# A change to a kernel

A Trainium2 kernel in raw Bass. Each change is traced through the code before it is run; then its result is given, and at the end why.

## The inputs

The reference program's inputs, by name, type and shape:

~~~text
L0_attn_hidden_states: float32 [2, 512, 256]
L0_attn_in_proj_w: float32 [1024, 256]
L0_attn_conv_w: float32 [512, 4]
L0_attn_conv_b: float32 [512]
L0_attn_x_proj_w: float32 [160, 512]
L0_attn_dt_proj_w: float32 [512, 128]
L0_attn_dt_proj_b: float32 [512]
L0_attn_A_log: float32 [512, 16]
L0_attn_D: float32 [512]
L0_attn_out_proj_w: float32 [256, 512]
L0_ffn_gate_w: float32 [64, 256]
L0_ffn_w13: float32 [64, 256, 256]
L0_ffn_w2: float32 [64, 256, 128]
~~~

## The kernel

This version passes the check below. Parts that the changes do not touch are left out, as marked.

~~~python
from contextlib import ExitStack
import concourse.bass as bass
from concourse import mybir
F32 = mybir.dt.float32
BF16 = mybir.dt.bfloat16
I32 = mybir.dt.int32
U32 = mybir.dt.uint32
ALU = mybir.AluOpType
ACT = mybir.ActivationFunctionType
AX = mybir.AxisListType
P = 128
B, L, DM = 2, 512, 256
DI, NS, DC, R = 512, 16, 4, 128
E, K, INTER = 64, 8, 128
T = B * L
NT = T // P
KD = DM // P
DT = DI // P
G = B * DT
UNITS = G * NS
TILES = T * K // P + E
WGU = KD * 2 * INTER
WCOL = WGU + DM
PAIRS = TILES // 2
LAG = 4
EPS = 1e-5
C = 2
CW, CB, DTB, DSKIP, ALOG, NPAR = 0, DC, DC + 1, DC + 2, DC + 3, DC + 3 + NS
assert UNITS == P and TILES == 128 and NT == G and L == 512 and DM == 2 * P and 2 * INTER == DM
def program(nc, x, w_in, par, w_x, w_dt, w_out, w_gate, w_moe, out, bc_dram, slot_x, slot_y):
    with ExitStack() as ctx:
        def sb(name, shape, dt=F32):
            return ctx.enter_context(nc.sbuf_tensor(name, shape, dt))
        def sem(name):
            return ctx.enter_context(nc.semaphore(name))
        x_sb = sb("x_sb", [P, NT, DM])
        xw = sb("xw", [P, 2, KD * T])
        xpad = sb("xpad", [P, B, DT, L + DC - 1])
        u = sb("u", [P, B, DT, L])
        dt_sb = sb("dt_sb", [P, G, L])
        dtu = sb("dtu", [P, G, L])
# ... lines 42 to 59 left out
        tau = sb("tau", [E, TILES])
# ... lines 61 to 73 left out
        m8 = sb("m8", [P, NT, K])
        k8 = sb("k8", [P, NT, K])
        c8 = sb("c8", [P, NT, K])
        slot = sb("slot", [P, NT * K], U32)
        slot_r = sb("slot_r", [P, NT * K], U32)
        half = sb("half", [P, 2, NT * K], U32)
        place = sb("place", [P, 2, NT * K], U32)
        n_tile = sb("n_tile", [E, 1])
        n_junk = sb("n_junk", [E, 8])
        base = sb("base", [E, 1])
        upto = sb("upto", [E, 1])
        tile_e = sb("tile_e", [1, TILES], I32)
        pair_e = sb("pair_e", [1, PAIRS], I32)
        xg = sb("xg", [P, 2, 2, DM])
        th = sb("th", [P, 2 * INTER])
        gt = sb("gt", [P, 2 * INTER])
        hp = sb("hp", [P, L])
        PS = [ctx.enter_context(nc.psum_tensor(f"bank{i}", [P, 512], F32)) for i in range(8)]
        xT = xw[:, 0].rearrange("p (k t) -> p k t", k=KD)
        win = xw[:, 1].rearrange("p (k e) -> p k e", k=KD)
        zeros = bc[:, 0:2].rearrange("p a b l -> p (a b l)")
        wflat = wring[0:E].rearrange("p a b -> p (a b)")
        cum, cmp = wflat[:, 0:T], wflat[:, T:T + TILES]
        bcs = dbu
        dtr = hc
# ... lines 99 to 105 left out
        ysb = x_sb[:, 4:8].rearrange("p (a b) d -> p a b d", a=2)
        hps = [hp[:], mask[:].rearrange("p t e -> p (t e)")]
        w_all = wring[:].rearrange("p a b -> p (a b)")
        diag = w_all[:, 0:2 * K * P].rearrange("p (k q) -> p k q", k=2 * K)
        whole = [w_all[:, i * L:(i + 1) * L] for i in range(6)]
        sp_e = [dA[:, 0], dA[:, 1]] + whole
        hc_first = whole + [wdt[:], xg[:, 0].rearrange("p j d -> p (j d)"), xg[:, 1].rearrange("p j d -> p (j d)"),
                            wx[:].rearrange("p t n -> p (t n)")[:, 0:L]] + [
            f[:].rearrange("p t e -> p (t e)") for f in (mask, prob, key)] + [hp[:], hc[:, 0], hc[:, 1]]
        hc_end = [hc[:, 0], hc[:, 1], xg[:, 0].rearrange("p j d -> p (j d)"), xg[:, 1].rearrange("p j d -> p (j d)")] + [
            f[:].rearrange("p t e -> p (t e)") for f in (prob, mask, key)] + [whole[4]]
        u_g = u[:].rearrange("p b d l -> p (b d) l")
        rows = [xw[:, 0].rearrange("p (k d) -> p k d", k=K),
                xw[:, 1].rearrange("p (k d) -> p k d", k=K),
                dt_sb[:, 0:DT].rearrange("p g l -> p (g l)").rearrange("p (k d) -> p k d", k=K),
                dtu[:, 0:DT].rearrange("p g l -> p (g l)").rearrange("p (k d) -> p k d", k=K)]
        room = xw[:].rearrange("p a b -> p (a b)")
        w_buf = [room[:, i * WCOL:(i + 1) * WCOL] for i in range(4)] + [wring[:, i] for i in range(4)]
        x_buf = [xg[:].rearrange("p a j d -> p (a j) d"), room[:, 4 * WCOL:4 * WCOL + 4 * DM].rearrange("p (j d) -> p j d", j=4)]
        Y_ACC, ROW, H, XT, GU, YT = PS[0], [PS[1], PS[2]], PS[3], PS[4], [PS[5], PS[6]], PS[7]
        def dA_light(n):
            return ROW[n % 2][:] if n % NS else dA[:, 0]
        OUT = [PS[i][:, 0:DM] for i in (4, 5, 6, 7, 1, 2, 4, 5)]
        ld_x, ld_x1, ld_gate, ld_in, ld_par, ld_wx, ld_wdt, ld_wout = map(
            sem, "ld_x ld_x1 ld_gate ld_in ld_par ld_wx ld_wdt ld_wout".split())
        consts, zset = sem("consts"), sem("zset")
        zeroed = sem("zeroed")
        ln, sd_ready = sem("ln"), sem("sd_ready")
        xt_ps, xt_ready = sem("xt_ps"), sem("xt_ready")
        pe_r, rt, ac_r = sem("pe_r"), sem("rt"), sem("ac_r")
        paired, ids = sem("paired"), sem("ids")
        in_ps, in_ready, in_tap = sem("in_ps"), sem("in_ready"), sem("in_tap")
        conv = [sem(f"conv{d}") for d in range(DT)]
        u_ready = sem("u_ready")
        bc_ps, bc_row, bc_st = map(sem, "bc_ps bc_row bc_st".split())
        bc_ld = [sem(f"bc_ld{q}") for q in range(NS // 4)]
        split, picked = sem("split"), sem("picked")
        row_ps = [sem("row_ps0"), sem("row_ps1")]
        row_ok = [sem("row_ok0"), sem("row_ok1")]
        dr_ps, dr_ready = sem("dr_ps"), sem("dr_ready")
        dt_ps, dt_abs, dt_max = sem("dt_ps"), sem("dt_abs"), sem("dt_max")
        sp_x, sp_s, sp_c, sp_ln, sp_v, a_exp, small = map(sem, "sp_x sp_s sp_c sp_ln sp_v a_exp small".split())
        scat, ld_res = sem("scat"), sem("ld_res")
# ... lines 149 to 152 left out
        y_st = [sem("y_st0"), sem("y_st1")]
        t_ok, xc_ok, gu_ok, th_ok, gt_ok, hh_ok, ye_ok, yc_ok = map(
            sem, "t_ok xc_ok gu_ok th_ok gt_ok hh_ok ye_ok yc_ok".split())
        tick = sem("tick")
        g_ld = [sem(f"g_ld{i}") for i in range(4)]
        z_ps, z_ok, c8_eq, c8_pr, c8_ok = map(sem, "z_ps z_ok c8_eq c8_pr c8_ok".split())
        dg_ok, cb_ok, cb_out, o_ps, fin, o_st = map(sem, "dg_ok cb_ok cb_out o_ps fin o_st".split())
# ... lines 160 to 164 left out
        CONSTS = 6
        RT_SUB, RT_PROB, RT_MAX, RT_REP, RT_MASK = 2, 5, 5 + NT, 5 + 2 * NT, 6 + 2 * NT
        RT_CUM0, RT_CUM, RT_NT, RT_BASE, RT_UPTO, RT_POS, RT_CMP, RT_KEY = range(RT_MASK + 1, RT_MASK + 9)
        RT_K8 = RT_KEY + NT
        RT_SLOT, RT_SLOT1, RT_TILE = RT_K8 + 1, RT_K8 + 2, RT_K8 + 3
        SP_STEPS = 3
        G1, GH, G2, G3 = 1, DT - 1, G - 2, G - 1
        QG = NS // 2
        RING, PART = 8, 4
        LIGHT = 3 * QG // 2
        V_HEAVY, V_LAST = (GH - G1) * LIGHT, (GH - G1) * LIGHT + 2 * QG
        assert V_LAST + (G2 - GH - 1) * LIGHT == PAIRS
        ZERO_DMAS = 16
        Z_BANK = [PS[i] for i in (0, 1, 2, 3, 1, 2, 4, 5)]
        PROJ = {9: (4, 0), 11: (4, 1), 13: (5, 0), 15: (5, 1), 17: (6, 0), 19: (6, 1), 21: (7, 0), 23: (7, 1),
                25: (6, 2), 27: (7, 2), 29: (4, 2), 30: (5, 2)}
        block = ctx.enter_context(nc.Block())
        def at(t, i):
            return t[:, bass.ds(i, 1)].rearrange("p a l -> p (a l)")
        @block.sync
        def _(sp):
            sp.dma_start(x_sb[:, 0:NT // 2], x_t[:, 0:NT // 2]).then_inc(ld_x, 16)
            sp.dma_start(x_sb[:, NT // 2:NT], x_t[:, NT // 2:NT]).then_inc(ld_x1, 16)
            sp.dma_start(wgate[:], w_gate.rearrange("(k p) e -> p k e", p=P)).then_inc(ld_gate, 16)
            sp.dma_start(win, w_in.rearrange("(k p) e -> p k e", p=P)).then_inc(ld_in, 16)
            sp.dma_start(pars[:], par.rearrange("(t p) n -> p t n", p=P)).then_inc(ld_par, 16)
# ... lines 191 to 203 left out
            for q in range(NS // 4):
                for c in range(2):
                    sp.dma_start(bc[:, 4 * q:4 * q + 4, c], bc_v[c, 4 * q:4 * q + 4].partition_broadcast(P)).then_inc(bc_ld[q], 16)
            sp.wait_ge(ids, 1)
            for j in range(2):
                sp.sem_inc(y_st[j], 16)
            for j in (6, 7):
                sp.sem_inc(w_ld[j], 16)
            def load_w(p, i):
                both = sp.value_load(pair_e[0:1, bass.ds(p, 1)], min_val=0, max_val=E * E - 1)
                for j, e in enumerate((both & (E - 1), (both >> 6).with_bounds(min_val=0, max_val=E - 1))):
                    sp.dma_start(w_buf[2 * i + j], w_moe[bass.ds(e, 1)].rearrange("a p n -> p (a n)")).then_inc(w_ld[2 * i + j], 16)
            def load_x(o, i):
                sp.dma_start(x_buf[i], slot_x_t[bass.ds(o, 1)].rearrange("a p j d -> p (a j) d")).then_inc(xg_ld[i], 16)
            def store_y(o, j):
                sp.dma_start(slot_y_t[bass.ds(o, 1), j].rearrange("a p j d -> p (a j) d"), ysb[:, j]).then_inc(y_st[j], 16)
            sp.wait_ge(z_ps, G)
            for i in range(2):
                load_w(i, i)
            sp.wait_ge(scat, 16 * NT * K)
            sp.wait_ge(acc_ok, 3 * PART + C)
            for i in range(2):
                load_x(i, i)
            def steps(O, last=False):
                for i in range(4):
                    p = 4 * O + i
                    if not last and i % 2:
                        sp.wait_ge(t_ok, p + 1)
                        load_x(2 * O + i // 2 + 2, i // 2)
                    if not last or i < 2:
                        sp.wait_ge(ye_ok, p + 1 + C)
                        load_w(p + 2, (i + 2) % 4)
                    sp.wait_ge(yc_ok, p + 1 + C)
                    store_y(2 * O + i // 2, i % 2)
            with sp.Fori(0, PAIRS // 4 - 1) as O:
                steps(O)
            steps(PAIRS // 4 - 1, last=True)
            for j in range(2):
                sp.wait_ge(yc_ok, PAIRS + j + 1 + C)
                store_y(PAIRS // 2, j)
            sp.wait_ge(gu_ok, PAIRS + 1 + C)
            for j in range(2):
                sp.wait_ge(y_st[j], 16 * (PAIRS // 2 + 1) + 16)
            sp.dma_start(x_sb[:], x_t).then_inc(ld_res, 16)
            for t in range(NT):
                if t < NT - 1:
                    sp.wait_ge(cb_out, t + 1)
                else:
                    sp.wait_ge(fin, K + 1)
                sp.dma_start(out_t[:, t], x_sb[:, t]).then_inc(o_st, 16)
            sp.wait_ge(o_st, 16 * NT)
        @block.gpsimd
        def _(pool):
            nc.gpsimd.memset(zeros, 0.0).then_inc(zset, 1)
            nc.gpsimd.memset(ones[:], 1.0).then_inc(consts, 1)
            nc.gpsimd.memset(xpad[:, :, :, 0:DC - 1], 0.0).then_inc(consts, 1)
            nc.gpsimd.iota(thr[:], [[P, 8]], base=0, channel_multiplier=0,
                           allow_small_or_imprecise_dtypes=True).then_inc(consts, 1)
            nc.gpsimd.iota(tau[:], [[1, TILES]], base=0, channel_multiplier=0,
                           allow_small_or_imprecise_dtypes=True).then_inc(consts, 1)
            pool.wait_ge(consts, 4)
            nc.gpsimd.affine_select(out=ident[:], in_=ones[:], compare_op=ALU.is_equal, fill=0.0, base=0,
                                    pattern=[[-1, P]], channel_multiplier=1).then_inc(consts, 1)
            nc.gpsimd.affine_select(out=tri[:], in_=ones[0:E, 0:E], compare_op=ALU.is_gt, fill=0.0, base=0,
                                    pattern=[[1, E]], channel_multiplier=-1).then_inc(consts, 1)
            pool.wait_ge(consts, CONSTS)
            pool.wait_ge(rt, RT_SLOT)
            pool.wait_ge(zeroed, 16 * ZERO_DMAS)
            for t in range(NT):
                for k in range(K):
                    pool.indirect_dma_start(
                        slot_x, bass.IndirectOffsetOnAxis(ap=slot[:, t * K + k:t * K + k + 1], axis=0),
                        x_sb[:, t, :], None).then_inc(scat, 16)
            def spread_u(g, n, j):
                pool.wait_ge(scan_ok, g * NS + n + C - 1)
                pool.sem_inc(tick, 1)
                nc.gpsimd.tensor_tensor(dbu[:, j], at(dtu, g), bc[:, bass.ds(n, 1), 0].rearrange(
                    "p a l -> p (a l)"), ALU.mult).then_inc(dbu_ok, 1)
            def add_pair(r, j):
                pool.wait_ge(hc_ok, G1 * NS + 2 * r + 2 + C)
                pool.wait_ge(acc_ok, G1 * NS + 2 * r - 2 + C)
                nc.gpsimd.tensor_tensor(hps[j], hc[:, 0], hc[:, 1], ALU.add).then_inc(hp_ok, 1)
            def pairs(g, q):
                for i in range(2):
                    for j in range(2):
                        spread_u(g, 4 * q + 2 * i + j, j)
                    add_pair((g - G1) * QG + 2 * q + i - 1, 1 - i)
            with pool.Fori(G1, DT) as g:
                with pool.Fori(0, QG // 2) as q:
                    pairs(g, q)
            pool.wait_ge(row_ok[0], NS + 1)
            with pool.Fori(DT, G2) as g:
                with pool.Fori(0, QG // 2) as q:
                    pairs(g, q)
            add_pair((G2 - G1) * QG - 1, 1)
            for j in range(2):
                pool.wait_ge(y_st[j], 16 * (PAIRS // 2 + 1) + 16)
            pool.wait_ge(z_ps, G)
            pool.wait_ge(dA_ok, DT * NS)
            pool.wait_ge(dbu_ok, (DT - 1) * NS)
            pool.wait_ge(dbv_ok, NS)
            for t in range(NT):
                if t >= 4:
                    pool.wait_ge(cb_ok, K * (t - 2))
                for k in range(K):
                    pool.indirect_dma_start(
                        rows[t % 4][:, k, :], None, slot_y,
                        bass.IndirectOffsetOnAxis(ap=slot_r[:, t * K + k:t * K + k + 1], axis=0)).then_inc(g_ld[t % 4], 16)
        @block.vector
        def _(dve):
            def conv_block(d):
                dve.wait_ge(in_ready, 2 * d + 2)
                dve.wait_ge(in_tap, 2 * d + 2)
                for j in range(DC - 1):
                    if j:
                        dve.wait_ge(conv[d], j)
                    nc.vector.scalar_tensor_tensor(u[:, :, d], xpad[:, :, d, j:j + L], pars[:, d, CW + j:CW + j + 1],
                                                   u[:, :, d], ALU.mult, ALU.add).then_inc(conv[d], 1)
            for t in range(NT):
                if t % (NT // 2) == 0:
                    dve.wait_ge([ld_x, ld_x1][t // (NT // 2)], 16)
                nc.vector.bn_stats(stats[:, t], x_sb[:, t]).then_inc(ln, 1)
            dve.wait_ge(ln, NT)
            for t in range(NT):
                nc.vector.bn_aggr(mv[:, t], stats[:, t]).then_inc(ln, 1)
            dve.wait_ge(ln, 2 * NT)
            nc.vector.tensor_scalar(ve[:], mv[:, :, 1], EPS, None, ALU.add).then_inc(ln, 1)
            dve.wait_ge(sd_ready, 1)
            nc.vector.reciprocal(rstd[:], sd[:]).then_inc(ln, 1)
            dve.wait_ge(ln, 2 * NT + 2)
            for t in range(NT):
                nc.vector.tensor_scalar(x_sb[:, t], x_sb[:, t], mv[:, t, 0:1], rstd[:, t:t + 1],
                                        ALU.subtract, ALU.mult).then_inc(ln, 1)
            for h in range(2):
                dve.wait_ge(xt_ps, 2 * h + 1)
# ... lines 339 to 344 left out
            dve.wait_ge(ac_r, 1)
            nc.vector.tensor_reduce(sm[:], prob[:], AX.X, ALU.add).then_inc(rt, 1)
            dve.wait_ge(rt, 3)
            nc.vector.reciprocal(rs[:], sm[:]).then_inc(rt, 1)
            dve.wait_ge(rt, 4)
            nc.vector.tensor_tensor(prob[:], prob[:], rs[:].unsqueeze(2).broadcast_to([P, NT, E]), ALU.mult).then_inc(rt, 1)
            dve.wait_ge(rt, RT_PROB)
            for t in range(NT):
# ... lines 353 to 356 left out
            dve.wait_ge(rt, RT_REP)
            nc.vector.tensor_scalar(mask[:], mask[:], 0.0, None, ALU.is_lt).then_inc(rt, 1)
            dve.wait_ge(ld_par, 16)
            dve.wait_ge(consts, CONSTS)
# ... lines 361 to 363 left out
            zrow = zeros[0:E, 0:512]
            nc.vector.tensor_tensor_scan(cum[:, 0:512], zrow, PS[5][0:E, :], 0.0, ALU.add, ALU.add).then_inc(rt, 1)
            dve.wait_ge(rt, RT_CUM0)
            nc.vector.tensor_tensor_scan(cum[:, 512:1024], zrow, PS[6][0:E, :], cum[:, 511:512], ALU.add, ALU.add).then_inc(rt, 1)
            dve.wait_ge(rt, RT_CUM)
            nc.vector.tensor_scalar(n_junk[:], thr[:], cum[:, T - 1:T], None, ALU.is_lt, ALU.add,
                                    accum_out=n_tile[:]).then_inc(rt, 1)
            dve.wait_ge(pe_r, 3)
            nc.vector.tensor_scalar(base[:], PS[4][0:E, 0:1], float(P), None, ALU.mult).then_inc(rt, 1)
            dve.wait_ge(rt, RT_NT)
            nc.vector.tensor_tensor(upto[:], PS[4][0:E, 0:1], n_tile[:], ALU.add).then_inc(rt, 1)
            dve.wait_ge(rt, RT_BASE)
            nc.vector.tensor_scalar(cum, cum, base[:], None, ALU.add).then_inc(rt, 1)
            dve.wait_ge(rt, RT_UPTO)
            nc.vector.tensor_scalar(cmp, tau[:], upto[:], None, ALU.is_ge).then_inc(rt, 1)
            dve.wait_ge(pe_r, 4)
            nc.vector.tensor_tensor(key[:].rearrange("p t e -> p (t e)"), mask[:].rearrange("p t e -> p (t e)"),
                                    PS[7][:], ALU.mult).then_inc(rt, 1)
            dve.wait_ge(rt, RT_KEY)
            for t in range(NT):
# ... lines 384 to 387 left out
            for i, first in enumerate((-1.0, float(LAG * P - 1))):
                nc.vector.tensor_scalar(both[i], k8f, first, None, ALU.add).then_inc(paired, 1)
            for i in range(2):
                dve.wait_ge(paired, 2 if i == 0 else 4)
                nc.vector.tensor_scalar(half[:, i], both[i], 7, 3, ALU.logical_shift_right, ALU.bitwise_and).then_inc(paired, 1)
                nc.vector.tensor_scalar(place[:, i], both[i], P - 1, 2, ALU.bitwise_and, ALU.logical_shift_left).then_inc(paired, 1)
            for i in range(2):
                dve.wait_ge(paired, 6 + i)
                nc.vector.tensor_scalar(both[i], both[i], 9, 9, ALU.logical_shift_right, ALU.logical_shift_left).then_inc(paired, 1)
            for i in range(2):
                dve.wait_ge(paired, 8 + i)
                nc.vector.tensor_tensor(half[:, i], half[:, i], place[:, i], ALU.bitwise_or).then_inc(paired, 1)
            for i in range(2):
                dve.wait_ge(paired, 9 + i)
                nc.vector.tensor_tensor(both[i], both[i], half[:, i], ALU.bitwise_or).then_inc(rt, 1)
            dve.wait_ge(pe_r, 5)
            nc.vector.tensor_scalar(tile_e[:], PS[4][0:1, P:P + TILES], float(E - 1), None, ALU.min).then_inc(rt, 1)
            of_pair = tile_e[:].rearrange("a (p j) -> a p j", j=2)
            dve.wait_ge(rt, RT_TILE)
            nc.vector.scalar_tensor_tensor(pair_e[:], of_pair[:, :, 1], float(E), of_pair[:, :, 0], ALU.mult, ALU.add).then_inc(ids, 1)
            for d in range(1, DT):
                conv_block(d)
            nc.vector.tensor_tensor(pick[:], ident[0:3 * 2 * NS, 0:2 * NS], ident[0:3 * 2 * NS, 2 * NS:2 * 2 * NS], ALU.add).then_inc(picked, 1)
            def pick_key(t):
                nc.vector.tensor_tensor(picks, key[:, t:t + 2].unsqueeze(2).broadcast_to([P, 2, K, E]),
                                        k8[:, t:t + 2].unsqueeze(3).broadcast_to([P, 2, K, E]), ALU.is_equal).then_inc(c8_eq, 1)
            def pick_prob(t):
                dve.wait_ge(c8_eq, t // 2 + 1)
                nc.vector.tensor_tensor(picks, picks, prob[:, t:t + 2].unsqueeze(2).broadcast_to([P, 2, K, E]),
                                        ALU.mult).then_inc(c8_pr, 1)
            def weigh(t):
                dve.wait_ge(c8_pr, t // 2 + 1)
                nc.vector.tensor_reduce(c8[:, t:t + 2], picks, AX.X, ALU.add).then_inc(c8_ok, 1)
            for t in (0, 2, 4):
                if t:
# ... lines 423 to 427 left out
            for b in range(B):
                nc.vector.tensor_scalar(a_neg[:, b * DT:(b + 1) * DT], a_pos[:], -1.0, None, ALU.mult).then_inc(small, 1)
                nc.vector.tensor_copy(d_col[:, b * DT:(b + 1) * DT], pars[:, :, DSKIP:DSKIP + 1]).then_inc(small, 1)
            nc.vector.tensor_scalar(dtb2[:], pars[:, :, DTB:DTB + 1], 2.0, None, ALU.mult).then_inc(small, 1)
            dve.wait_ge(small, 5)
            dve.wait_ge(picked, 1)
            nc.vector.tensor_tensor(pick[:], pick[:], ident[0:3 * 2 * NS, 2 * 2 * NS:3 * 2 * NS], ALU.add).then_inc(picked, 1)
            dve.wait_ge(split, 1)
            nc.vector.tensor_tensor(rest[0:3 * 2 * NS], PS[3][0:3 * 2 * NS, :], parts[:], ALU.subtract).then_inc(split, 1)
            dve.wait_ge(split, 2)
            for i in range(1, 3):
                lo = slice(i * 2 * NS, (i + 1) * 2 * NS)
                nc.vector.tensor_copy(parts[lo], rest[lo]).then_inc(split, 1)
            dve.wait_ge(split, 4)
            nc.vector.tensor_tensor(parts[lo], rest[lo], parts[lo], ALU.subtract).then_inc(split, 1)
            def over_zero(g):
                dve.wait_ge(dt_abs, g + 1)
                nc.vector.tensor_scalar(dt_sb[:, g], PS[4 + g % 4][:], dtb2[:, g % DT], 0.0, ALU.add, ALU.max).then_inc(dt_max, 1)
            def plus_one(g):
                dve.wait_ge(sp_x, g + 1)
                nc.vector.tensor_scalar(sp_l[:, g], sp_e[g], 1.0, None, ALU.add).then_inc(sp_s, 1)
            def rounded(g):
                dve.wait_ge(sp_s, g + 1)
                nc.vector.scalar_tensor_tensor(sp_e[g], sp_l[:, g], -1.0, sp_e[g], ALU.add, ALU.subtract).then_inc(sp_c, 1)
            def softplus(g):
                dve.wait_ge(sp_ln, g + 1)
                nc.vector.tensor_tensor(sp_l[:, g], sp_l[:, g], sp_e[g], ALU.subtract).then_inc(sp_v, 1)
                dve.wait_ge(sp_v, SP_STEPS * g + 1)
                nc.vector.tensor_tensor(dt_sb[:, g], dt_sb[:, g], sp_l[:, g], ALU.add).then_inc(sp_v, 1)
                dve.wait_ge(sp_v, SP_STEPS * g + 2)
                nc.vector.tensor_tensor(dtu[:, g], dt_sb[:, g], u_g[:, g], ALU.mult).then_inc(sp_v, 1)
            for g in range(G):
                over_zero(g)
# ... lines 461 to 481 left out
            def spread_u(g, n, j):
                dve.wait_ge(scan_ok, g * NS + n + C - 1)
                nc.vector.tensor_tensor(dbu[:, j], at(dtu, g), bc[:, bass.ds(n, 1), 0].rearrange("p a l -> p (a l)"),
                                        ALU.mult).then_inc(dbv_ok, 1)
            def scan(g, n, j, fall=None):
                s = g * NS + n
                dve.wait_ge(dA_ok, s + 1)
                dve.wait_ge(hc_ok, s + C)
                nc.vector.tensor_tensor_scan(H[:], dA[:, j] if fall is None else fall, dbu[:, j], 0.0, ALU.mult, ALU.add).then_inc(scan_ok, 1)
            def times_c(g, n, j, ring=None):
                s = g * NS + n
                dve.wait_ge(scan_ok, s + C + 1)
                nc.vector.tensor_tensor(ring[n % len(ring)] if ring else hc[:, j], H[:], bc[:, bass.ds(n, 1), 1].rearrange("p a l -> p (a l)"),
                                        ALU.mult).then_inc(hc_ok, 1)
            def finish_group(g):
                dve.wait_ge(acc_ok, (g + 1) * NS + C)
                nc.vector.scalar_tensor_tensor(at(u_g, g), at(u_g, g), at(d_col, g), Y_ACC[:], ALU.mult, ALU.add).then_inc(y_out, 1)
                dve.wait_ge(y_out, g + 2)
                nc.vector.tensor_tensor(at(u_g, g), at(u_g, g), at(z_sb, g), ALU.mult).then_inc(yz_ok, 1)
            def hidden(p, i):
                bank = GU[1 - i]
                dve.wait_ge(th_ok, p + 1)
                nc.vector.scalar_tensor_tensor(gt[:], th[:], 1.0, bank[:, 0:2 * INTER], ALU.add, ALU.mult).then_inc(gt_ok, 1)
                dve.wait_ge(ye_ok, p + C)
                dve.wait_ge(gt_ok, p + 1)
                nc.vector.scalar_tensor_tensor(hh[:, 2 - 2 * i:4 - 2 * i].rearrange("p a i -> p (a i)"), gt[:], 0.5,
                                               bank[:, 2 * INTER:4 * INTER], ALU.mult, ALU.mult).then_inc(hh_ok, 1)
            def pair0(g, q, count, ring, after=None):
                for j in range(2):
                    n = 2 * q + j
                    if n % PART == 0 and g and (n >= RING or g == G3):
                        dve.wait_ge(acc_ok, g * NS + n - RING + PART + C)
                    dve.wait_ge(dbv_ok, count + n + 1)
                    scan(g, n, j)
                    if j == 0 or after is None:
                        spread_u(g, n + 1, 1 - j)
                    elif len(after):
                        spread_u(after[0], 0, 0)
                    times_c(g, n, j, ring)
# ... lines 521 to 544 left out
            def row_c(m):
                dve.wait_ge(row_ps[1], m + 1)
                dve.wait_ge(hc_ok, (DT - 1) * NS + m + 1 + C)
                nc.vector.tensor_copy(bc[:, bass.ds(m, 1), 1].rearrange("p a l -> p (a l)"), ROW[1][:]).then_inc(row_ok[1], 1)
            def heavy(q, rows):
                for j in range(2):
                    n = 2 * q + j
                    dve.wait_ge(dbu_ok, (GH - G1) * NS + n + 1)
                    scan(GH, n, j)
                    hidden(V_HEAVY + n, j)
                    if j == 0:
                        dve.wait_ge(hp_ok, (GH - G1) * QG + q + 1)
                    times_c(GH, n, j)
                    if rows:
                        row_c(n - 2)
            dve.wait_ge(acc_ok, 3 * PART + C)
            dve.wait_ge(z_ok, G)
            with dve.Fori(G1, GH) as g:
# ... lines 563 to 573 left out
            spread_u(G2, 0, 0)
            dve.wait_ge(hp_ok, (G2 - G1) * QG + 1)
            dve.wait_ge(t_ok, PAIRS)
            dve.wait_ge(ye_ok, PAIRS + 2 + C)
            pair0(G2, 0, NS, hc_end)
            finish_group(G2 - 1)
            for q in range(1, QG - 1):
                pair0(G2, q, NS, hc_end)
            pair0(G2, QG - 1, NS, hc_end, (G3,))
            pair0(G3, 0, 2 * NS, hc_end)
            finish_group(G2)
            for q in range(1, QG - 1):
                pair0(G3, q, 2 * NS, hc_end)
            pair0(G3, QG - 1, 2 * NS, hc_end, ())
            finish_group(G3)
            t = NT - 1
            dve.wait_ge(ld_res, 16)
            dve.wait_ge(g_ld[t % 4], (t // 4 + 1) * 16 * K)
            for k in range(K):
                if k:
                    dve.wait_ge(fin, k)
                nc.vector.scalar_tensor_tensor(x_sb[:, t], rows[t % 4][:, k], c8[:, t, k:k + 1], x_sb[:, t],
                                               ALU.mult, ALU.add).then_inc(fin, 1)
            dve.wait_ge(fin, K)
            dve.wait_ge(o_ps, 4)
            nc.vector.tensor_tensor(x_sb[:, t], x_sb[:, t], OUT[t], ALU.add).then_inc(fin, 1)
        @block.scalar
        def _(act):
            act.wait_ge(ln, 2 * NT + 1)
            nc.scalar.activation(sd[:], ve[:], ACT.Sqrt).then_inc(sd_ready, 1)
            for h in range(2):
                act.wait_ge(xt_ps, 2 * h + 2)
                nc.scalar.copy(xT[:, 1, h * 512:(h + 1) * 512], PS[2 * h + 1][:]).then_inc(xt_ready, 1)
            act.wait_ge(ld_par, 16)
            nc.scalar.activation(a_pos[:], pars[:, :, ALOG:ALOG + NS], ACT.Exp).then_inc(a_exp, 1)
            act.wait_ge(rt, RT_SUB)
            nc.scalar.activation(prob[:], prob[:], ACT.Exp).then_inc(ac_r, 1)
            act.wait_ge(consts, CONSTS)
# ... lines 612 to 619 left out
            for b in range(B):
# ... lines 621 to 623 left out
                else:
                    nc.scalar.copy(parts[:], PS[3][0:3 * 2 * NS, :]).then_inc(split, 1)
            for b in range(B):
                act.wait_ge(dr_ps, b + 1)
                nc.scalar.copy(dtr[:, b], PS[b][:]).then_inc(dr_ready, 1)
            def keep_z(g):
                act.wait_ge(z_ps, g + 1)
                nc.scalar.copy(z_sb[:, g], Z_BANK[g][:]).then_inc(z_ok, 1)
            act.wait_ge(small, 5)
# ... lines 633 to 643 left out
            for s_ in (xc_ok, yc_ok):
                act.sem_inc(s_, C)
            def decay(g, n, j, fall=None):
                act.wait_ge(scan_ok, g * NS + n + C - 1)
                act.sem_inc(tick, 1)
                nc.scalar.activation(dA[:, j] if fall is None else fall, at(dt_sb, g), ACT.Exp, scale=a_neg[:, bass.ds(g, 1), bass.ds(n, 1)].rearrange(
                    "p a l -> p (a l)")).then_inc(dA_ok, 1)
# ... lines 651 to 654 left out
            def take_x(p, i):
                act.wait_ge(t_ok, p + 1)
                act.wait_ge(gu_ok, p + C)
                nc.scalar.copy(xTs[:, i].rearrange("p b d -> p (b d)"), XT[:]).then_inc(xc_ok, 1)
            def tanh(p, i):
                act.wait_ge(gu_ok, p + C + 1)
                act.wait_ge(hh_ok, p + C)
                nc.scalar.activation(th[:], GU[1 - i][:, 0:2 * INTER], ACT.Tanh, scale=0.5).then_inc(th_ok, 1)
            def take_y(p, i, half):
                act.wait_ge(ye_ok, p + C + 1)
                act.wait_ge(y_st[i], half * 16 + 16)
                nc.scalar.copy(ysb[:, i].rearrange("p b d -> p (b d)"), YT[:]).then_inc(yc_ok, 1)
            def row_b(m):
                act.wait_ge(row_ps[0], m + 1)
                act.wait_ge(dbu_ok, (DT - 1 - G1) * NS + m + 1)
                act.sem_inc(tick, 1)
                nc.scalar.copy(bc[:, bass.ds(m, 1), 0].rearrange("p a l -> p (a l)"), ROW[0][:]).then_inc(row_ok[0], 1)
            def light(g, p, half):
                for m in range(LIGHT):
# ... lines 674 to 684 left out
                    take_y(p + m, m % 2, half + m // 2)
            def heavy(q, rows, after=None):
                for j in range(2):
                    n = 2 * q + j
                    take_x(V_HEAVY + n, j)
                    if j == 0:
                        decay(GH, n + 1, 1)
                    else:
                        decay(*(after or (GH, n + 1)), 0)
                    tanh(V_HEAVY + n, j)
                    take_y(V_HEAVY + n, j, V_HEAVY // 2 + q)
                    if rows:
                        row_b(n - 2)
# ... lines 698 to 704 left out
            heavy(QG - 1, True, (GH + 1, 0))
            for m in range(NS - 2, NS):
                row_b(m)
            act.wait_ge(row_ok[1], NS + 1)
            with act.Fori(GH + 1, G2) as g:
                light(g, (g - GH - 1) * LIGHT + V_LAST, (g - GH - 1) * (LIGHT // 2) + V_LAST // 2)
            decay(G2, 1, 1)
            tanh(PAIRS, 0)
            for j in range(2):
                take_y(PAIRS + j, j, PAIRS // 2)
            act.wait_ge(c8_ok, NT // 2)
            act.wait_ge(ye_ok, PAIRS + 2 + C)
            with act.Fori(1, NS // 4 + 1) as q:
                for j in range(2):
                    decay(G2, 2 * q + j, j)
            def output(t):
                nc.scalar.copy(x_sb[:, t], OUT[t]).then_inc(cb_out, 1)
            for t in range(NT - 1):
                for i in range(4):
                    s = 4 * (t + 2) + i + 2
                    if s < 2 * NS:
                        decay(G2 + s // NS, s % NS, s % 2)
                    if i == 1 and 1 <= t <= 4:
                        act.wait_ge(cb_ok, t * K + K)
                        output(t - 1)
                    for k in (2 * i, 2 * i + 1):
                        if t:
                            act.wait_ge(cb_ok, (t - 1) * K + k + 1)
                        nc.scalar.activation(diag[:, t % 2 * K + k], ident[:], ACT.Copy, scale=c8[:, t, k:k + 1]).then_inc(dg_ok, 1)
            for t in range(4, NT - 1):
                act.wait_ge(o_ps, t - 3)
                output(t)
        @block.tensor
        def _(pe):
            pe.wait_ge(consts, CONSTS)
            for h in range(2):
                pe.wait_ge(ln, 2 * NT + 2 + (h + 1) * NT // 2)
                for k in range(KD):
                    for t in range(NT // 2):
                        mm = nc.tensor.transpose(PS[2 * h + k][:, t * P:(t + 1) * P],
                                                 x_sb[:, h * NT // 2 + t, k * P:(k + 1) * P], ident[:])
                    mm.then_inc(xt_ps, 1)
# ... lines 747 to 754 left out
            def project_in(i):
                d, b = i // B, i % B
                if i >= 4:
                    pe.wait_ge(in_tap, i - 3)
                for k in range(KD):
                    mm = nc.tensor.matmul(PS[i % 4][:], win[:, k, d * P:(d + 1) * P], xT[:, k, b * L:(b + 1) * L],
                                          start=(k == 0), stop=(k == KD - 1))
                mm.then_inc(in_ps, 1)
# ... lines 763 to 776 left out
            pe.wait_ge(rt, RT_CMP)
            nc.tensor.matmul(PS[4][0:1, P:P + TILES], ones[0:E, 0:1], cmp, start=True, stop=True).then_inc(pe_r, 1)
            project_in(6)
            project_in(7)
# ... lines 781 to 794 left out
            def project_dt(g):
                pe.wait_ge(dr_ready, g // DT + 1)
                if g >= 4:
                    pe.wait_ge(dt_max, g - 3)
                nc.tensor.matmul(PS[4 + g % 4][:], wdt[:, g % DT * P:(g % DT + 1) * P], dtr[:, g // DT],
                                 start=True, stop=True).then_inc(dt_ps, 1)
            def project_z(g):
# ... lines 802 to 804 left out
                if g == 3:
                    pe.wait_ge(split, 2)
                if 4 <= g < 6:
                    pe.wait_ge(z_ok, g - 2)
# ... lines 809 to 830 left out
            def sum_states(g, n, ring, count):
                pe.wait_ge(hc_ok, g * NS + n + C + 1)
                if n == 0:
                    pe.wait_ge(y_out, g + 1)
                mm = nc.tensor.matmul(Y_ACC[:], ident[:], ring[n % len(ring)], start=(n == 0), stop=True, skip_group_check=True)
                if count:
                    mm.then_inc(acc_ok, count)
# ... lines 838 to 840 left out
            def fetch(O, i):
                p = 4 * O + i
                pe.wait_ge(xg_ld[i // 2], O * 16 + 16)
                pe.wait_ge(xc_ok, p + C)
                for j in range(2):
                    for k in range(KD):
                        mm = nc.tensor.transpose(XT[:, (2 * j + k) * P:(2 * j + k + 1) * P],
                                                 x_buf[i // 2][:, 2 * (i % 2) + j, k * P:(k + 1) * P], ident[:])
                mm.then_inc(t_ok, 1)
            def gate_up(O, i):
                p = 4 * O + i
                pe.wait_ge(hh_ok, p + C - 1)
                for j in range(2):
                    w = (2 * i + 6) % 8 + j
                    pe.wait_ge(w_ld[w], O * 16 + 16)
                    for half in range(2):
                        for k in range(KD):
                            mm = nc.tensor.matmul(GU[1 - i % 2][:, (2 * half + j) * P:(2 * half + j + 1) * P],
                                                  w_buf[w][:, k * 2 * P + half * P:k * 2 * P + (half + 1) * P],
                                                  xTs[:, 1 - i % 2, j, k * P:(k + 1) * P], start=(k == 0), stop=(k == KD - 1))
                mm.then_inc(gu_ok, 1)
            def down(O, i):
                p = 4 * O + i
                pe.wait_ge(hh_ok, p + C)
                pe.wait_ge(yc_ok, p + C)
                for j in range(2):
                    mm = nc.tensor.matmul(YT[:, j * DM:(j + 1) * DM], hh[:, 2 * (i % 2) + j],
                                          w_buf[(2 * i + 4) % 8 + j][:, WGU:], start=True, stop=True)
                mm.then_inc(ye_ok, 1)
            def step(O, i):
                fetch(O, i)
                gate_up(O, i)
                down(O, i)
            def sum_pair(r, j, g=None):
                pe.wait_ge(hp_ok, r + 2)
                if g is not None:
                    pe.wait_ge(y_out, g + 1)
                nc.tensor.matmul(Y_ACC[:], ident[:], hps[j], start=(g is not None), stop=True,
                                 skip_group_check=True).then_inc(acc_ok, 2)
            def row(c, m):
                pe.wait_ge(row_ok[c], m + 1)
                nc.tensor.matmul(ROW[c][:], pick[:, bass.ds(c * NS + m, 1)].broadcast_to([3 * 2 * NS, P]), parts[:],
                                 start=True, stop=True).then_inc(row_ps[c], 1)
            def light(g, O):
                for m in range(LIGHT):
                    step(O + m // 4, m % 4)
                    if m % 3 != 1:
                        k = m // 3 * 2 + m % 3 // 2
                        sum_pair((g - G1) * QG + k - 1, (k + 1) % 2, g if k == 1 else None)
            def heavy(o, begin):
                for i in range(4):
                    q = 2 * o + i // 2
                    step(V_HEAVY // 4 + o, i)
                    if i % 2 == 0:
                        sum_pair((GH - G1) * QG + q - 1, (i // 2 + 1) % 2, GH if begin and i else None)
                    if i > 1 or not begin:
                        for c in range(2):
                            row(c, 2 * q + i % 2 - 2)
# ... lines 899 to 906 left out
            with pe.Fori(GH + 1, G2) as g:
                light(g, (g - GH - 1) * (LIGHT // 4) + V_LAST // 4)
            pe.wait_ge(xc_ok, PAIRS + C)
            gate_up(PAIRS // 4, 0)
            down(PAIRS // 4, 0)
            sum_pair((G2 - G1) * QG - 1, 1)
            down(PAIRS // 4, 1)
            def combine(t, ks):
                if ks[0] == 0:
                    nc.tensor.matmul(OUT[t], ident[:], x_sb[:, t], start=False, stop=False)
                    pe.wait_ge(g_ld[t % 4], (t // 4 + 1) * 16 * K)
                for k in ks:
                    pe.wait_ge(dg_ok, t * K + k + 1)
                    nc.tensor.matmul(OUT[t], diag[:, t % 2 * K + k], rows[t % 4][:, k], start=False,
                                     stop=(k == K - 1 and t < 4)).then_inc(cb_ok, 1)
            def project_out(t, k):
                b, c = t // (L // P), t % (L // P)
                return nc.tensor.matmul(OUT[t], u[:, b, k, c * P:(c + 1) * P], wout[:, k], start=(k == 0),
                                        stop=(k == DT - 1 and t >= 4))
            pe.wait_ge(ld_wout, 16)
            pe.wait_ge(yz_ok, DT)
            pe.wait_ge(hh_ok, PAIRS + 1 + C)
            for n in range(NS // 2):
                sum_states(G2, n, hc_end, PART if n % PART == PART - 1 else 0)
                if n == 6:
                    pe.wait_ge(yc_ok, PAIRS + 2 + C)
                for k in (n % 2 * 2, n % 2 * 2 + 1):
                    project_out(n // 2, k)
            pe.wait_ge(ld_res, 16)
            for s in range(NS // 2, 2 * NS):
                n, i = s % NS, s % 4
                sum_states(G2 + s // NS, n, hc_end, PART if n % PART == PART - 1 else 0)
                combine(s // 4 - 2, (2 * i, 2 * i + 1))
                if s in PROJ:
                    t, k = PROJ[s]
                    pe.wait_ge(yz_ok, DT + k + 1)
                    if k == 0:
                        if t >= 6:
                            pe.wait_ge(cb_out, t - 5)
                        else:
                            pe.wait_ge(row_ok[t - 4], NS + 1)
                    project_out(t, k)
            combine(NT - 2, range(K))
            pe.wait_ge(yz_ok, G)
            for t in range(4, NT):
                project_out(t, DT - 1).then_inc(o_ps, 1)
def kernel(**inputs):
    import numpy as np
    import concourse.bacc as bacc
    from concourse.bass_utils import run_bass_kernel_spmd as run
    a = {k: np.asarray(v) for k, v in inputs.items()}
    x = a["L0_attn_hidden_states"].reshape(T, DM)
    par = np.concatenate([a["L0_attn_conv_w"], a["L0_attn_conv_b"][:, None], a["L0_attn_dt_proj_b"][:, None],
                          a["L0_attn_D"][:, None], a["L0_attn_A_log"]], axis=1)
    w_x = a["L0_attn_x_proj_w"].T
    w13 = a["L0_ffn_w13"].transpose(0, 2, 1)
    w13 = w13.reshape(E, KD, P, 2 * INTER).transpose(0, 2, 1, 3).reshape(E, P, KD * 2 * INTER)
    w_moe = np.concatenate([w13, a["L0_ffn_w2"].transpose(0, 2, 1)], axis=2)
    arrays = {
        "x": x, "w_in": a["L0_attn_in_proj_w"].T, "par": par, "w_x": np.concatenate([w_x[:, 0:R]] + 3 * [w_x[:, R:]], axis=1),
        "w_dt": a["L0_attn_dt_proj_w"].T, "w_out": a["L0_attn_out_proj_w"].T, "w_gate": a["L0_ffn_gate_w"].T,
        "w_moe": w_moe,
    }
    arrays = {k: np.ascontiguousarray(v) for k, v in arrays.items()}
    nc = bacc.Bacc("TRN2", target_bir_lowering=False, num_devices=1)
    args = [nc.dram_tensor(k, v.shape, F32, kind="ExternalInput").ap() for k, v in arrays.items()]
    out = nc.dram_tensor("out", (T, DM), F32, kind="ExternalOutput").ap()
    bc_dram = nc.dram_tensor("bc_dram", (2 * NS, L), F32).ap()
    slot_x = nc.dram_tensor("slot_x", (TILES * P, DM), F32).ap()
    slot_y = nc.dram_tensor("slot_y", ((TILES + LAG) * P, DM), F32).ap()
    program(nc, *args, out, bc_dram, slot_x, slot_y)
    r = run(nc, [arrays], core_ids=[0])
    return r.results[0]["out"].reshape(B, L, DM)
~~~

## The check

Each version is built for the chip and then run in the instruction-level simulator with its race detector on. The run must end, and the outputs must be finite and agree with the reference within bounds. A version can fail by a data race, a semaphore race, a deadlock, NaN or inf, wrong values, a read of memory that it has not written, or a refusal by the build. The simulator fills memory that was never written with NaN and refuses most reads of bytes that still belong to an earlier tile. The race detector takes semaphore waits and drains, with what follows from them, as order. Queue order serves between TensorE's matmuls and transposes, except in the row-tile case below; on another engine it does not order a compute instruction's write after an earlier compute instruction's read, whatever the distance. It also counts as data races, when nothing orders them, two engines on one PSUM bank and 32-partition quadrant, reads included; two matmuls from different row tiles of one tiling mode into one bank and quadrant; and two Pool instructions in which different Q7 cores both read or both write the same 16 partitions, the cores being counted from each operand's start partition. A wait on an engine's compute instruction covers its earlier compute instructions. Most reads of SBUF or PSUM bytes last written under another tensor's name are refused, padding included.

## Change 1, to the kernel above

~~~diff
--- before.py
+++ after.py
@@ -83,6 +83,9 @@
         base = sb("base", [E, 1])
         upto = sb("upto", [E, 1])
         tile_e = sb("tile_e", [1, TILES], I32)
+        t_sum = sb("t_sum", [1, 1])
+        t_up = sb("t_up", [1, 1], U32)
+        stores = sb("stores", [1, 1], I32)
         pair_e = sb("pair_e", [1, PAIRS], I32)
         xg = sb("xg", [P, 2, 2, DM])
         th = sb("th", [P, 2 * INTER])
@@ -115,10 +118,10 @@
         hc_end = [hc[:, 0], hc[:, 1], xg[:, 0].rearrange("p j d -> p (j d)"), xg[:, 1].rearrange("p j d -> p (j d)")] + [
             f[:].rearrange("p t e -> p (t e)") for f in (prob, mask, key)] + [whole[4]]
         u_g = u[:].rearrange("p b d l -> p (b d) l")
-        rows = [xw[:, 0].rearrange("p (k d) -> p k d", k=K),
-                xw[:, 1].rearrange("p (k d) -> p k d", k=K),
-                dt_sb[:, 0:DT].rearrange("p g l -> p (g l)").rearrange("p (k d) -> p k d", k=K),
-                dtu[:, 0:DT].rearrange("p g l -> p (g l)").rearrange("p (k d) -> p k d", k=K)]
+        rows = [dt_sb[:, 0:DT].rearrange("p g l -> p (g l)").rearrange("p (k d) -> p k d", k=K),
+                dtu[:, 0:DT].rearrange("p g l -> p (g l)").rearrange("p (k d) -> p k d", k=K),
+                xw[:, 0].rearrange("p (k d) -> p k d", k=K),
+                xw[:, 1].rearrange("p (k d) -> p k d", k=K)]
         room = xw[:].rearrange("p a b -> p (a b)")
         w_buf = [room[:, i * WCOL:(i + 1) * WCOL] for i in range(4)] + [wring[:, i] for i in range(4)]
         x_buf = [xg[:].rearrange("p a j d -> p (a j) d"), room[:, 4 * WCOL:4 * WCOL + 4 * DM].rearrange("p (j d) -> p j d", j=4)]
@@ -133,7 +136,7 @@
         ln, sd_ready = sem("ln"), sem("sd_ready")
         xt_ps, xt_ready = sem("xt_ps"), sem("xt_ready")
         pe_r, rt, ac_r = sem("pe_r"), sem("rt"), sem("ac_r")
-        paired, ids = sem("paired"), sem("ids")
+        paired, ids, counted = sem("paired"), sem("ids"), sem("counted")
         in_ps, in_ready, in_tap = sem("in_ps"), sem("in_ready"), sem("in_tap")
         conv = [sem(f"conv{d}") for d in range(DT)]
         u_ready = sem("u_ready")
@@ -175,6 +178,7 @@
         V_HEAVY, V_LAST = (GH - G1) * LIGHT, (GH - G1) * LIGHT + 2 * QG
         assert V_LAST + (G2 - GH - 1) * LIGHT == PAIRS
         ZERO_DMAS = 16
+        FIRST = 6
         Z_BANK = [PS[i] for i in (0, 1, 2, 3, 1, 2, 4, 5)]
         PROJ = {9: (4, 0), 11: (4, 1), 13: (5, 0), 15: (5, 1), 17: (6, 0), 19: (6, 1), 21: (7, 0), 23: (7, 1),
                 25: (6, 2), 27: (7, 2), 29: (4, 2), 30: (5, 2)}
@@ -246,10 +250,10 @@
                 sp.wait_ge(y_st[j], 16 * (PAIRS // 2 + 1) + 16)
             sp.dma_start(x_sb[:], x_t).then_inc(ld_res, 16)
             for t in range(NT):
-                if t < NT - 1:
-                    sp.wait_ge(cb_out, t + 1)
+                if t in (5, 7):
+                    sp.wait_ge(fin, t // 2 - 1)
                 else:
-                    sp.wait_ge(fin, K + 1)
+                    sp.wait_ge(cb_out, t + 1 if t < 5 else NT - 2)
                 sp.dma_start(out_t[:, t], x_sb[:, t]).then_inc(o_st, 16)
             sp.wait_ge(o_st, 16 * NT)
         @block.gpsimd
@@ -296,13 +300,18 @@
                 with pool.Fori(0, QG // 2) as q:
                     pairs(g, q)
             add_pair((G2 - G1) * QG - 1, 1)
-            for j in range(2):
-                pool.wait_ge(y_st[j], 16 * (PAIRS // 2 + 1) + 16)
-            pool.wait_ge(z_ps, G)
             pool.wait_ge(dA_ok, DT * NS)
             pool.wait_ge(dbu_ok, (DT - 1) * NS)
             pool.wait_ge(dbv_ok, NS)
-            for t in range(NT):
+            pool.wait_ge(counted, 3)
+            landed = pool.value_load(stores[0:1, 0:1], min_val=16, max_val=16 * (PAIRS // 2 + 1) + 16)
+            for j in range(2):
+                pool.wait_ge(y_st[j], landed)
+            for t in range(NT):
+                if t == 2:
+                    pool.wait_ge(t_ok, PAIRS)
+                    pool.wait_ge(ye_ok, PAIRS + 2 + C)
+                    pool.wait_ge(z_ps, G)
                 if t >= 4:
                     pool.wait_ge(cb_ok, K * (t - 2))
                 for k in range(K):
@@ -402,9 +411,15 @@
                 nc.vector.tensor_tensor(both[i], both[i], half[:, i], ALU.bitwise_or).then_inc(rt, 1)
             dve.wait_ge(pe_r, 5)
             nc.vector.tensor_scalar(tile_e[:], PS[4][0:1, P:P + TILES], float(E - 1), None, ALU.min).then_inc(rt, 1)
+            nc.vector.tensor_scalar(tau[0:1], PS[4][0:1, P:P + TILES], float(E), None, ALU.is_lt, ALU.add,
+                                    accum_out=t_sum[:]).then_inc(counted, 1)
             of_pair = tile_e[:].rearrange("a (p j) -> a p j", j=2)
             dve.wait_ge(rt, RT_TILE)
             nc.vector.scalar_tensor_tensor(pair_e[:], of_pair[:, :, 1], float(E), of_pair[:, :, 0], ALU.mult, ALU.add).then_inc(ids, 1)
+            dve.wait_ge(counted, 1)
+            nc.vector.tensor_scalar(t_up[:], t_sum[:], 11.0, None, ALU.add).then_inc(counted, 1)
+            dve.wait_ge(counted, 2)
+            nc.vector.tensor_scalar(stores[:], t_up[:], 2, 4, ALU.logical_shift_right, ALU.logical_shift_left).then_inc(counted, 1)
             for d in range(1, DT):
                 conv_block(d)
             nc.vector.tensor_tensor(pick[:], ident[0:3 * 2 * NS, 0:2 * NS], ident[0:3 * 2 * NS, 2 * NS:2 * 2 * NS], ALU.add).then_inc(picked, 1)
@@ -586,17 +601,9 @@
                 pair0(G3, q, 2 * NS, hc_end)
             pair0(G3, QG - 1, 2 * NS, hc_end, ())
             finish_group(G3)
-            t = NT - 1
-            dve.wait_ge(ld_res, 16)
-            dve.wait_ge(g_ld[t % 4], (t // 4 + 1) * 16 * K)
-            for k in range(K):
-                if k:
-                    dve.wait_ge(fin, k)
-                nc.vector.scalar_tensor_tensor(x_sb[:, t], rows[t % 4][:, k], c8[:, t, k:k + 1], x_sb[:, t],
-                                               ALU.mult, ALU.add).then_inc(fin, 1)
-            dve.wait_ge(fin, K)
-            dve.wait_ge(o_ps, 4)
-            nc.vector.tensor_tensor(x_sb[:, t], x_sb[:, t], OUT[t], ALU.add).then_inc(fin, 1)
+            for t in (5, 7):
+                dve.wait_ge(o_ps, t - 3)
+                nc.vector.tensor_copy(x_sb[:, t], OUT[t]).then_inc(fin, 1)
         @block.scalar
         def _(act):
             act.wait_ge(ln, 2 * NT + 1)
@@ -714,24 +721,24 @@
                 take_y(PAIRS + j, j, PAIRS // 2)
             act.wait_ge(c8_ok, NT // 2)
             act.wait_ge(ye_ok, PAIRS + 2 + C)
-            with act.Fori(1, NS // 4 + 1) as q:
+            with act.Fori(1, NS // 4) as q:
                 for j in range(2):
                     decay(G2, 2 * q + j, j)
             def output(t):
                 nc.scalar.copy(x_sb[:, t], OUT[t]).then_inc(cb_out, 1)
-            for t in range(NT - 1):
-                for i in range(4):
-                    s = 4 * (t + 2) + i + 2
+            for t in range(NT):
+                for i in range(3):
+                    s = 3 * t + i + 8
                     if s < 2 * NS:
                         decay(G2 + s // NS, s % NS, s % 2)
                     if i == 1 and 1 <= t <= 4:
                         act.wait_ge(cb_ok, t * K + K)
                         output(t - 1)
-                    for k in (2 * i, 2 * i + 1):
+                    for k in range(3 * i, min(3 * i + 3, K)):
                         if t:
                             act.wait_ge(cb_ok, (t - 1) * K + k + 1)
                         nc.scalar.activation(diag[:, t % 2 * K + k], ident[:], ACT.Copy, scale=c8[:, t, k:k + 1]).then_inc(dg_ok, 1)
-            for t in range(4, NT - 1):
+            for t in (4, 6):
                 act.wait_ge(o_ps, t - 3)
                 output(t)
         @block.tensor
@@ -926,17 +933,19 @@
             pe.wait_ge(ld_wout, 16)
             pe.wait_ge(yz_ok, DT)
             pe.wait_ge(hh_ok, PAIRS + 1 + C)
-            for n in range(NS // 2):
-                sum_states(G2, n, hc_end, PART if n % PART == PART - 1 else 0)
-                if n == 6:
+            for s in range(2 * NS):
+                n = s % NS
+                if s == FIRST:
+                    pe.wait_ge(ld_res, 16)
+                sum_states(G2 + s // NS, n, hc_end, PART if n % PART == PART - 1 else 0)
+                if s == 6:
                     pe.wait_ge(yc_ok, PAIRS + 2 + C)
-                for k in (n % 2 * 2, n % 2 * 2 + 1):
-                    project_out(n // 2, k)
-            pe.wait_ge(ld_res, 16)
-            for s in range(NS // 2, 2 * NS):
-                n, i = s % NS, s % 4
-                sum_states(G2 + s // NS, n, hc_end, PART if n % PART == PART - 1 else 0)
-                combine(s // 4 - 2, (2 * i, 2 * i + 1))
+                if s < NS // 2:
+                    for k in (s % 2 * 2, s % 2 * 2 + 1):
+                        project_out(s // 2, k)
+                if FIRST <= s < FIRST + 3 * NT:
+                    i = (s - FIRST) % 3
+                    combine((s - FIRST) // 3, range(3 * i, min(3 * i + 3, K)))
                 if s in PROJ:
                     t, k = PROJ[s]
                     pe.wait_ge(yz_ok, DT + k + 1)
@@ -946,9 +955,8 @@
                         else:
                             pe.wait_ge(row_ok[t - 4], NS + 1)
                     project_out(t, k)
-            combine(NT - 2, range(K))
             pe.wait_ge(yz_ok, G)
-            for t in range(4, NT):
+            for t in (4, 5, 6, 7):
                 project_out(t, DT - 1).then_inc(o_ps, 1)
 def kernel(**inputs):
     import numpy as np
~~~

### Trace

1. The hunks, in order.
 - New tensors `t_sum` F32, `t_up` U32, `stores` I32, each `[1, 1]`.
 - `rows` reordered: 0 and 1 are now `dt_sb[:, 0:4]` and `dtu[:, 0:4]`, 2 and 3 are the halves of `xw`.
 - New semaphore `counted`; new `FIRST = 6`.
 - SP: output stores of t=5 and t=7 wait on `fin`, the others on `cb_out`.
 - Pool: the full `y_st` waits become a wait for the loaded value `landed`; the waits for `xw` move to `t == 2`.
 - DVE: a count of tiles, written over `tau[0:1]`, then an add and two shifts; the tail becomes copies of `OUT[5]` and `OUT[7]`.
 - ACT: one `Fori` trip less, three diag steps per t instead of four, t up to 7; output of 4 and 6 only at the end.
 - PE: one loop over s = 0..31, combines in thirds from s=6, tile 7 included.

2. Is `landed` large enough? `tile_e` is a clipped count, so raw `PS[4]` is an expert id below 64 for a real tile and 64 past the end; the `is_lt` sum is N real tiles. `t_up` = N+11 and `stores` = 16*floor((N+11)/4). `slot_r` places tile v four tiles later, in group (v+4)//4. The last real one is (N+3)//4. `y_st[j]` starts with 16, so that group's store completes at 16*((N+3)//4 + 2) = 16*((N+11)//4): equal. For N=128 this is 16*34 = 544, the old constant 16*33+16. For N=96: last tile 95, group 24, need 416; floor(107/4)=26, 416. The value fits the load's bounds.

3. Can different increments meet that intermediate wait? Each store follows `yc_ok`, and `take_y` does `act.wait_ge(y_st[i], half * 16 + 16)` before refilling the same `ysb`. Two stores on one `y_st[j]` are therefore never in flight together, which answers the Trainium skill's DMA page warning about DMAs sharing a semaphore.

4. Later stores still write `slot_y` while Pool gathers. Do they share bytes? Groups above (N+3)//4 hold no real slot, and the gathered rows come from `slot_r`, real slots only. The footprints are disjoint if the detector takes the actual indices. The scatter to `slot_x` issues 64 indirect DMAs without waits between them and passes, so whole-tensor footprints would already collide there. A small doubt remains, since that is write against write.

5. The new DVE operands. `tau[0:1]` is overwritten after `cmp` read it on the same queue, which is not ordered by queue. `dve.wait_ge(pe_r, 5)` stands before, and that increment comes from a matmul behind `pe.wait_ge(rt, RT_CMP)`, so the read is finished. `PS[4]` is read once more: could PE write it next? `project_dt(0)` waits `dr_ready`, whose data need all of `u`, including `conv_block(3)`, issued on DVE after this read; the precise wait lines are left out, but that dependence is needed for the data. `t_sum`, `t_up` and `stores` are chained by `counted` 1 and 2; Pool waits 3. The accumulate form is that of `n_tile`. The shift takes U32 and gives I32, where the passing shifts give U32; the raw bits are a small positive number, and the Trainium skill does not say that the two must agree.

6. Gathers for t=0, 1 into `dt_sb[:, 0:4]` and `dtu[:, 0:4]`. Readers: decays of groups 0..3 (`dA_ok` 64 covers them), Pool's spreads of groups 1..3 (`dbu_ok` 48), DVE's of group 0 (`dbv_ok` 16). All three waits precede t=0. Groups 6 and 7 use indices 6 and 7, untouched.

7. Gathers for t=2, 3 into `xw`. The room holds `w_buf` 0..3 and `x_buf[1]`: 4*768+1024 = 4096, all of it. Readers are transposes (`t_ok` 64), gate/up and down matmuls (`ye_ok` PAIRS+2+C, the last down), and `z_ps` G for `win` and `xT`. The load DMAs: the last `load_x` is group 28+1+2 = 31 and the last `load_w` pair 63; both were waited on by PE before those increments. That closes the moved waits.

8. Reuse at t>=4. `pool.wait_ge(cb_ok, K * (t - 2))` with `rows[t % 4]` needs combine(t-4) finished, that is K*(t-3) without a start value. Does this deadlock? The old ACT line `cb_ok, t * K + K` before `output(t - 1)` at t=1 would wait for 16 with only combine(0) possible, so a start value of K must be in a line left out. With it every use agrees: Pool t=4 waits combine(0), and diag t waits combine(t-2).

9. ACT decays. `decay(G2, 1, 1)`, then `Fori(1, 4)` gives n=2..7. Then s = 3*t+i+8: t=0 gives 8, 9, 10; t=4 gives 20, 21, 22; t=7 gives 29, 30, 31. None missing or doubled, slot s%2 each.

10. PE against ACT and DVE for a cycle. At s=6 PE combines k=0..2 of t=0, needing diags after decay 8, which needs scan 6. At s=7: decay 9, scan 7. At s=8: decay 10, scan 8, whose ring wait asks for sums 0..3, already issued. Generally decay s+2 needs scan s, which needs sums no later than s-4. At s=18: decay 20, scan 18, whose s=16 wait needs sums 0..11. At s=29, combine(7, 6..7) needs decay 31, scan 29, with sums up to 23. `output(t-1)` waits for combine(t-1), ended at s=3t+5, which needs only earlier diags. No cycle appears.

11. `ld_res` at s=6: SP needs the last `y_st` and `gu_ok`; ACT's last `take_y` precedes its decays of `G2` from n=2 on and needs downs already issued. Nothing there needs s>=6. `project_out(3)` on `PS[7]` still follows the `yc_ok` wait at s=6.

12. PSUM groups. Combines start at s = 6, 9, 12, 15, 18, 21, 24, 27; the k=0 projections for t=4..7 are at 9, 13, 17, 21, all before. t=0..3 are projected by s=7. `OUT[6]` reuses `PS[4]` at s=17 after `cb_out` 1, from ACT t=1; `OUT[7]` reuses `PS[5]` at s=21 after `cb_out` 2, from ACT t=2. Combine(7) now adds residual and eight rows on PE before `project_out(7, 3)`, so the removed DVE adds are replaced.

13. The tail. `o_ps` counts 1..4 for t=4..7. DVE waits 2 and 4 and reads `PS[2]` and `PS[5]`; ACT waits 1 and 3 and reads `PS[1]` and `PS[4]`. Later PE writes go to other banks each time. The residual matmul reads x_sb before `o_ps`, and PE waited `ld_res`, so the overwrite is ordered. SP: t=5 gives `fin` 1, t=7 gives `fin` 2, t=6 gives `cb_out` 6, and outputs 0..4 and 6 are six increments.

14. Weighing: no certain fault was found. The riskiest new access is the early gather of `slot_y` beside remaining stores, closed by `pool.wait_ge(y_st[j], landed)` with the exact count of step 2 and disjoint rows. Second is the U32-to-I32 shift. The forecast is that the version passes.

Verdict before the run: it passes the check (chance of passing: 82 in 100).

### Result

The version was refused by the build.

~~~text
AssertionError: tensor_scalar: the bit-vector op pair op0=logical_shift_right, op1=logical_shift_left needs in0 and out of the same dtype, got in0 dt.uint32 and out dt.int32 (the compiler back end: "TSP bitVec op cannot do cast, so input/output dtype must match")
  line 985, in kernel: program(nc, *args, out, bc_dram, slot_x, slot_y)
  line 321, in program: @block.vector
  line 422, in _: nc.vector.tensor_scalar(stores[:], t_up[:], 2, 4, ALU.logical_shift_right, ALU.logical_shift_left).then_inc(counted, 1)
~~~

## Trying a fix

The message refuses one `tensor_scalar`: op0 `logical_shift_right` and op1 `logical_shift_left` form a bit-vector pair, in0 is uint32 and out is int32, and such a pair cannot cast. The last two-shift line of the `counted` chain reads `t_up`, which the change declares `[1, 1], U32`, and writes `stores`, declared `[1, 1], I32`. Step 14 named this shift only as a risk, and step 3's printed precedent in the kernel, `half` and `place`, stays U32 throughout. A repair can give both operands one 4-byte integer dtype. `stores` feeds `pool.value_load`, and the loaded `pair_e` is I32, so `t_up` is the one to change. The add that writes it computes a small whole number from F32, as `tile_e` receives from its `min`. N+11 is at most 139, so its int32 and uint32 bits agree. No other printed new line pairs unequal dtypes in a bit operation.

~~~diff
--- before.py
+++ after.py
@@ -85,5 +85,5 @@
         tile_e = sb("tile_e", [1, TILES], I32)
         t_sum = sb("t_sum", [1, 1])
-        t_up = sb("t_up", [1, 1], U32)
+        t_up = sb("t_up", [1, 1], I32)
         stores = sb("stores", [1, 1], I32)
         pair_e = sb("pair_e", [1, PAIRS], I32)
~~~

Both shifts now read and write int32, so the named build refusal should go, and the value 16*floor((N+11)/4) is unchanged. The form is new in one respect: the passing shifts all use uint32. The build stopped before any simulation, so a second fault may lie behind it, above all the early gathers of `slot_y` beside remaining stores, if the detector takes wider footprints than the actual rows. The traced waits otherwise close, which favours a pass. Chance of passing: 77 in 100.

The patched version passed the check.

The run confirms that the check accepts the patched version, early gathers included; it was not run on a chip. The patch cures the fault, adds no wait and gives up nothing. Declaring `stores` as U32 is another place to mend, untried here. The first paragraph's "step 3's printed precedent" is false: step 5 names the passing shifts. That those shifts read uint32 as well rests on a left-out line, the one that makes `both`; the printed U32 outputs `half` and `place`, with the rule of the message and a build that passes, imply it.

## Why change 1 failed

The rule comes from the message: a bit-vector op pair cannot cast, so input and output must share a dtype. It is a test of declared dtypes while the program is built, so the size of the value does not matter. The add that writes `t_up` is arithmetic and may convert from F32. Before the change this instruction did not exist, and Pool waited for the constant `16 * (PAIRS // 2 + 1) + 16`.

On a chip. The build refuses this version, so no program exists and nothing reaches a chip.

The trace in hindsight. Step 5 went wrong. It noted that "The shift takes U32 and gives I32, where the passing shifts give U32", then let it go, taking equal bits of a small positive number as enough. The Trainium skill's page "DVE: scalar operands, raw-bit mode, write accounting and state across instructions" says that in bit-vector mode the stream converters pass raw bits. Together with the two printed declarations, that marks a mixed pair as one the build may refuse. Step 14 ranked the shift second and still forecast a pass.

Step 4 argues loosely: the passing scatters write rows of `slot_x`, while its question concerned `slot_y` stores beside `slot_y` gathers, so they do not settle it, and the step itself kept a doubt. The refused build said nothing about it. The patched version keeps those early gathers and passes, so the check accepts them behind the wait for `landed`.

The count in step 2 is right: 128 tiles give 16*34 = 544.

Step 10 misses a wait. On DVE `finish_group(G2)` stands between scans 17 and 18 and waits for all sums of group `G2`, so scan 18 needs sums 0..15, not 0..11, and "sums no later than s-4" does not hold there. PE issues sum 15 before it reaches the combine of s=18, so the wait closes no cycle.

To carry over. When a change adds a shift or bitwise `tensor_scalar` on VectorE, compare the declared dtypes of its tensor input and its output: the build refuses the instruction when they differ, as with uint32 in and int32 out here, whatever the value.
